# A change to a kernel

A Trainium2 kernel in raw Bass. Each change is traced through the code before it is run; then its result is given, and at the end why.

## The inputs

The reference program's inputs, by name, type and shape:

~~~text
x: float32 [32, 64, 256]
ctx_2048: float32 [32, 64, 256]
g_xattn: float32 [1]
g_ffn: float32 [1]
L0_ffn_router_weight: float32 [64, 256]
L0_ffn_gate_up_proj: float32 [64, 256, 256]
L0_ffn_down_proj: float32 [64, 256, 128]
~~~

## The kernel

This version passes the check below. Parts that the changes do not touch are left out, as marked.

~~~python
from contextlib import ExitStack
import concourse.bass as bass
from concourse import mybir
F32 = mybir.dt.float32
BF16 = mybir.dt.bfloat16
F32R = mybir.dt.float32r
I32 = mybir.dt.int32
U16 = mybir.dt.uint16
ALU = mybir.AluOpType
ACT = mybir.ActivationFunctionType
AX_X = mybir.AxisListType.X
P = 128
D = 256
B, S = 32, 64
TOK = B * S
N_HEAD = 8
HR = S // N_HEAD
TILES = TOK // P
# ... lines 19 to 22 left out
MT = D // P
SCALE = float(HR) ** -0.5
EPS = 1e-5
VC = HR + 1
VW = (HPT - 1) // 2 * 3 * VC + VC + 32
E = 64
I = 128
K8 = 8
CAP = TOK + P
MAIN = 320
ROWS_J = (P, P, MAIN - 2 * P)
NJ = len(ROWS_J)
DEST = D
ROW = DEST + E // 2
DUMMY = E * CAP
SLOTS = 8
WS = 4
# ... lines 40 to 51 stand in the diff
        self.b = b
    def tile(self, d):
        return self.b + d
    def slot(self, d):
        return (self.b + d) % PW
    def count(self, d, per_tile, extra):
        return (self.b + d) * per_tile + extra
    def slot_count(self, d, per_use, extra=0):
        return ((self.b + d) // PW + 1) * per_use + extra
    def row_slot(self, d):
        return (self.b + d) % XS
    def row_slot_count(self, d, per_use):
        return ((self.b + d) // XS + 1) * per_use
    def has(self, d):
        return 0 <= self.b + d < TILES
def need(eng, sem, value):
    if isinstance(value, int) and value <= 0:
        return
    eng.wait_ge(sem, value)
PARTS = 2
QK = PARTS * PARTS * HR
MAXR = 2 * QK
ROWS_K = MAXR + PARTS * GROUPS
def head(u, j):
    return 8 * (u // 4) + 4 * j + 2 * (u % 2) + u // 2 % 2
def group(u):
    return 4 * (u // 4) + 2 * (u % 2) + u // 2 % 2
AR = 6
def folds(t):
    return t % 3 == 2
def build(nc, x, keys, vals, g_attn, g_ffn, rwt, wexp, out, debug=None):
    with ExitStack() as ctx:
        def sb(name, shape, dt=F32):
            return ctx.enter_context(nc.sbuf_tensor(name, shape, dt))
        def sem(name):
# ... lines 87 to 93 stand in the diff
        QS = sb("QS", [P, PW, PARTS, D], F32R)
        KR = sb("KR", [P, PW, D])
        KS = sb("KS", [P, PW, PARTS, D], F32R)
        V = sb("V", [P, PW, MT, VW])
        PE_T = sb("PE_T", [P, EXP_RING, MT * D])
        MX = sb("MX", [P, 2, MT, GROUPS])
        MXR = sb("MXR", [P, 2, MT, ROWS_K], F32R)
        MXS = MXR[:, :, :, MAXR:].rearrange("p h r (a g) -> p h r a g", g=GROUPS)
        O2 = sb("O2", [P, 2 * D])
        RD = sb("RD", [P, MT * HPT])
        N = sb("N", [P, MT, HR, HPT])
        ST1 = sb("ST1", [P, PW, 6])
        MV1 = sb("MV1", [P, PW, 2])
        RS1 = sb("RS1", [P, PW, 2])
        ST2 = sb("ST2", [P, PW, 6])
        MV2 = sb("MV2", [P, PW, 2])
        RS2 = sb("RS2", [P, PW, 2])
        XN2 = sb("XN2", [P, XS, ROW])
        XT2 = sb("XT2", [P, PW, D])
        RW = sb("RW", [P, MT, E])
# ... lines 114 to 125 left out
        IDX = sb("IDX", [P, XS, K8], I32)
        TG = sb("TG", [P, 2])
        GIN = sb("GIN", [P, 2])
        IDENT = sb("IDENT", [P, P])
        UPPER = sb("UPPER", [P, P], BF16)
        ONES = sb("ONES", [P, P], BF16)
        ONESF = sb("ONESF", [E, P])
        NHALF = sb("NHALF", [P, 1])
        SELC = sb("SELC", [P, GROUPS])
        SILU0 = sb("SILU0", [P, 1])
        IOTI = sb("IOTI", [P, E], I32)
        BASE1 = sb("BASE1", [P, E])
        FILL = sb("FILL", [P, 2, ROW])
        ROWS8_I = sb("ROWS8_I", [P, TILES * K8], I32)
        ROWS8 = sb("ROWS8", [P, TILES * K8])
        BEFORE = sb("BEFORE", [P, TILES])
        PRM = sb("PRM", [P, TILES, E])
        GOES = sb("GOES", [P, TILES, E], U16)
# ... lines 144 to 150 stand in the diff
        EI_I = sb("EI_I", [E, 2], I32)
        EI = sb("EI", [E, 2])
        CNT = sb("CNT", [E, 8])
        CNI = sb("CNI", [E, 2], I32)
        NTB = sb("NTB", [E, 1], BF16)
        A1 = PE_T[0:E, 8, 0:NO]
# ... lines 157 to 164 stand in the diff
        XET = exps(0, 2 * MT, MAIN).rearrange("p (b k) m -> p b k m", k=MT)
# ... lines 166 to 172 stand in the diff
        with ExitStack() as experts:
            XE = experts.enter_context(nc.sbuf_tensor("XE", [P, SLOTS, 2, ROW], F32))
            X3 = experts.enter_context(nc.sbuf_tensor("X3", [P, SLOTS // 2, ROW], F32))
            WP = experts.enter_context(nc.sbuf_tensor("WP", [P, WS, PARTS, WCOLS], F32R))
            XTP = experts.enter_context(nc.sbuf_tensor("XTP", [P, 2, PARTS, MT, 2 * MAIN], F32R))
            HP = experts.enter_context(nc.sbuf_tensor("HP", [P, 2, PARTS, MAIN], F32R))
            experts.enter_context(nc.sbuf_tensor("GAP", [P, P], F32))
            W = experts.enter_context(nc.sbuf_tensor("W", [P, SLOTS, WCOLS], F32))
        ACC = sb("ACC", [P, AR, K8, D])
        OT = sb("OT", [P, FS, D])
        FOLDS = [t for t in range(TILES) if folds(t)]
        DIAG = sb("DIAG", [P, len(FOLDS) * K8, P])
        def fold_ps(t):
            return SC[:, t // 3 % 2, 0, 0:D]
# ... lines 187 to 191 left out
        MISC_MAX4 = bass.AP(MISC_MAX.tensor, MISC_MAX.offset, [list(MISC_MAX.ap[0]), [0, GROUPS // 2], [1, D]])
# ... lines 193 to 200 left out
        XP = ST[:, 0:MT, :]
        GU = SC[:, :, :, 0:MAIN]
# ... lines 203 to 251 left out
        held = [sem(f"held_{n}") for n in ("sp", "dve", "pool", "act")]
# ... lines 253 to 256 left out
        indexed = sem("indexed")
        tab_pe = sem("tab_pe")
        tab_dve = sem("tab_dve")
        filled = sem("filled")
        w_in = [sem(f"w_in{n}") for n in range(SLOTS)]
        xe_in = [sem(f"xe_in{n}") for n in range(SLOTS)]
        x3_in = [sem(f"x3_in{n}") for n in range(SLOTS // 2)]
        xt_ps = sem("xt_ps")
        xt_high = sem("xt_high")
        xt_low = sem("xt_low")
        w_high = sem("w_high")
        w_low = sem("w_low")
        gu_ps = sem("gu_ps")
        silu_done = sem("silu_done")
        silu_table = sem("silu_table")
        h_done = sem("h_done")
        h_high = sem("h_high")
        h_low = sem("h_low")
# ... lines 275 to 281 stand in the diff
        o_xet = sem("o_xet")
        o_gu_ps = sem("o_gu_ps")
        o_silu = sem("o_silu")
        o_h = sem("o_h")
        o_y_ps = sem("o_y_ps")
        o_weighted = sem("o_weighted")
        o_added = sem("o_added")
        acc_in = [sem(f"acc_in{n}") for n in range(AR)]
        diag = sem("diag")
        folded = sem("folded")
        summed = sem("summed")
        added = sem("added")
        pair_out = [sem(f"pair_out{n}") for n in range(2)]
        fold_out = [sem(f"fold_out{n}") for n in range(2)]
        last_out = sem("last_out")
        SP_H, DVE_H, POOL_H, ACT_H = held
        def hold(eng, own, s, value):
            if isinstance(value, int):
                need(eng, s, value)
            else:
                eng.wait_ge(s, value)
                eng.sem_inc(own, 1)
        FILLS = E // 4 + 1
        TWO_FILLS = 5
        assert SLOTS % YS == 0 and SLOTS % 4 == 0
# ... lines 307 to 313 stand in the diff
            return slice(0, 2 * P + 2 * ROWS_J[2]) if n % 2 == 0 else slice(2 * P + 2 * ROWS_J[2], 2 * MAIN)
        def own(n):
            return slice(n % 2 * MAIN, (n % 2 + 1) * MAIN)
        def chunk(n, j):
            at = j * P if n % 2 == 0 else (j * P + ROWS_J[2]) % MAIN
            return slice(at, at + ROWS_J[j])
        def more(i, n):
            return not isinstance(i, int) or i * SLOTS + n < E
        UNITS = HPT // 2
        def strips(scr, s, j):
            return scr[s].rearrange("a c (p t m) -> (a c) p t m", p=2, t=2)[:, :, j, :]
        def q_strips(eng, s):
            for j in range(2):
                for c in range(2):
                    to = QK * j + QK // 2 * c
                    eng.dma_start(QC[to:to + QK // 2, s].bitcast(F32).rearrange("r (p g) d -> r p (g d)", p=2),
# ... lines 330 to 348 left out
        def _(sp):
# ... lines 350 to 355 left out
            sp.dma_start(GIN[:, 0:1], bass.AP(g_attn.tensor, 0, [[0, P], [1, 1]])).then_inc(gates_in, 16)
            sp.dma_start(GIN[:, 1:2], bass.AP(g_ffn.tensor, 0, [[0, P], [1, 1]])).then_inc(gates_in, 16)
# ... lines 358 to 371 left out
            def k_read(T, d):
# ... lines 373 to 375 left out
                for j in range(2):
                    for at, of, n in ((0, 0, 2 * HR), (2 * HR, HR, HR), (3 * HR, 0, HR)):
                        to = QK * j + at
                        sp.dma_start(KP[to:to + n, s].bitcast(F32)
# ... lines 380 to 391 left out
            def load_weights(i, n):
                e = i * SLOTS + n
                sp.dma_start(W[:, n, :], wexp[bass.ds(e, 1)].rearrange("a p c -> (a p) c")).then_inc(w_in[n], 16)
# ... lines 395 to 410 left out
                    k_write(T, 2)
                    q_write(T, 2)
            turns(turn)
            for n in range(SLOTS):
                load_weights(0, n)
            for n in range(PW):
                uses = 16 * len(range(n, TILES, PW))
                sp.wait_ge(kr_in[n], uses)
                sp.wait_ge(k_in[n], 6 * uses)
                sp.wait_ge(q_in[n], 4 * uses)
                sp.wait_ge(v_in[n], uses)
                sp.wait_ge(k_out[n], uses)
                sp.wait_ge(q_out[n], uses)
            sp.wait_ge(st_done, HPT * TILES)
# ... lines 425 to 439 stand in the diff
                load_others(n, at)
            sp.wait_ge(tab_dve, TAB_OPS)
            at0, at1 = places(0, 0), places(0, 1)
            for n in range(XS):
                sp.wait_ge(dispatched[n], 16 * K8 * len(range(n, TILES, XS)))
            sp.wait_ge(filled, 16 * FILLS)
            load_others(0, at0)
            load_others(1, at1)
            load_first(0, at0)
            load_first(1, at1)
            for n in range(2, SLOTS):
                load_rows(0, n)
            over = sp.value_load(TAB[0:1, TAB_N - 1:TAB_N], min_val=0, max_val=NO)
            with sp.Fori(1, E // SLOTS) as i:
                for n in range(SLOTS):
                    hold(sp, SP_H, y_weighted, (i * SLOTS + n - SLOTS) * NJ + NJ)
                    hold(sp, SP_H, indexed, (i * SLOTS + n - SLOTS) * 2 + 2)
                    load_weights(i, n)
# ... lines 458 to 465 stand in the diff
                    e = sp.value_load(TAB[0:1, bass.ds(i + NO, 1)], min_val=0, max_val=E - 1)
                    hold(sp, SP_H, o_free, i + 1)
                    sp.dma_start(XE[:, 0, 0, :], x_rows[bass.ds(r, P), :]).then_inc(o_loaded, 16)
                    sp.dma_start(W[:, 0, :], wexp[bass.ds(e, 1)].rearrange("a p c -> (a p) c")
                                 ).then_inc(o_loaded, 16)
                sp.wait_ge(o_added, 16 * NO)
            for t in range(TILES):
                of = t - AR
                if of >= 0 and folds(of):
                    sp.wait_ge(folded, of // 3 + 1)
                elif of >= 0:
                    sp.wait_ge(summed, 2 * K8 * (of // 3 + 1))
                sp.dma_start(ACC[:, t % AR].rearrange("p k d -> p (k d)"),
                             y_rows[t * P * K8:(t + 1) * P * K8, :].rearrange("(p k) d -> p (k d)", k=K8)
# ... lines 480 to 486 left out
        def _(pool):
# ... lines 488 to 492 left out
            nc.gpsimd.iota(IOTI[:, :], pattern=[[CAP, E]], base=1 + P, channel_multiplier=0).then_inc(pool_const, 1)
            nc.gpsimd.memset(FILL[:, :, :], 0.0).then_inc(pool_const, 1)
            nc.gpsimd.iota(ROWS8_I[:, :].rearrange("p (t k) -> p t k", k=K8), pattern=[[P * K8, TILES], [1, K8]], base=0,
                           channel_multiplier=K8).then_inc(pool_const, 1)
            nc.gpsimd.iota(NI_I[:, :], pattern=[[1, NO]], base=0, channel_multiplier=0).then_inc(pool_const, 1)
            nc.gpsimd.iota(EI_I[:, 0:1], pattern=[[1, 1]], base=0, channel_multiplier=1).then_inc(pool_const, 1)
            nc.gpsimd.iota(EI_I[:, 1:2], pattern=[[1, 1]], base=0, channel_multiplier=CAP).then_inc(pool_const, 1)
            pool.wait_ge(pool_const, 10)
            for n in range(2):
                nc.gpsimd.iota(FILL[:, n, DEST:ROW].bitcast(U16), pattern=[[0, E]], base=TOK * K8,
                               channel_multiplier=1).then_inc(pool_const, 1)
            nc.gpsimd.affine_select(out=IDENT[:, :], in_=IDENT[:, :], compare_op=ALU.not_equal, fill=1.0, base=0,
                                    pattern=[[-1, P]], channel_multiplier=1).then_inc(pool_const, 1)
            nc.gpsimd.affine_select(out=UPPER[:, :], in_=UPPER[:, :], compare_op=ALU.is_gt, fill=0.0, base=0,
                                    pattern=[[1, P]], channel_multiplier=-1).then_inc(pool_const, 1)
            nc.gpsimd.affine_select(out=SELC[:, :], in_=SELC[:, :], compare_op=ALU.not_equal, fill=1.0, base=-MAXR,
                                    pattern=[[-1, GROUPS]], channel_multiplier=1).then_inc(pool_const, 1)
            pool.wait_ge(pool_const, 16)
            nc.gpsimd.affine_select(out=SELC[:, :], in_=SELC[:, :], compare_op=ALU.not_equal, fill=1.0,
                                    base=-MAXR - GROUPS, pattern=[[-1, GROUPS]], channel_multiplier=1
                                    ).then_inc(pool_const, 1)
            pool.wait_ge(pool_const, 17)
            def fill(n):
                if n < E // 4:
# ... lines 517 to 523 stand in the diff
                nc.gpsimd.tensor_tensor(rs[:, s, 0:1], mv[:, s, 1:2], NHALF[:, :], ALU.pow).then_inc(done, 1)
                need(pool, done, T.count(d, 2, 1))
                nc.gpsimd.tensor_scalar(rs[:, s, 1:2], mv[:, s, 0:1], rs[:, s, 0:1], -1.0, ALU.mult, ALU.mult).then_inc(done, 1)
            def key_low(T, d):
                s = T.slot(d)
                if T.has(d - PW):
                    need(pool, k_out[s], T.slot_count(d - PW, 16))
                need(pool, k_high, T.count(d, 1, 1))
                nc.gpsimd.tensor_tensor(KS[:, s, 1], KR[:, s], KS[:, s, 0].bitcast(F32), ALU.subtract
                                        ).then_inc(k_low, 1)
            def fills(T, k):
                n = 2 * T.b + k if T.b < TWO_FILLS else T.b + TWO_FILLS
                if n < FILLS and (k == 0 or T.b < TWO_FILLS):
                    pool.wait_ge(scored, UNITS * T.b + 4 * k + 1)
                    fill(n)
            def keep(T):
                if T.has(-4):
                    need(pool, ranked, T.count(-4, 1, 1))
                    nc.gpsimd.tensor_copy(GOES[:, T.b - 4], XN2[:, T.row_slot(-4), DEST:ROW].bitcast(U16)).then_inc(kept, 1)
                    nc.gpsimd.tensor_tensor(PRM[:, T.b - 4], PR[:, T.slot(-4)], MASK[:, T.slot(-4)], ALU.mult).then_inc(kept, 1)
            def dispatch(T, a, b):
                if T.has(-4):
# ... lines 546 to 549 left out
                    for k in range(a, b):
                        if k in (2, 4, 6) and T.has(-1) and T.b < TILES - 1:
                            need(pool, st_done, T.count(-1, HPT, 4 + 2 * k))
                        pool.indirect_dma_start(x_rows, bass.IndirectOffsetOnAxis(ap=IDX[:, rows, k:k + 1], axis=0),
# ... lines 554 to 587 left out
            end(TILES - 1)
            pool.wait_ge(tab_dve, TAB_OPS)
            over = pool.value_load(TAB[0:1, TAB_N - 1:TAB_N], min_val=0, max_val=NO)
            def send(i, n):
                e = i * SLOTS + n
                hold(pool, POOL_H, indexed, e * 2 + 2)
                for j in range(2):
                    hold(pool, POOL_H, y_weighted, e * NJ + (j + 1))
                    if j and more(i, n + 4):
                        hold(pool, POOL_H, xt_high, e + 5)
                    pool.indirect_dma_start(
                        y_rows, bass.IndirectOffsetOnAxis(ap=IDXE[:, n % YS, j:j + 1], axis=0),
                        Y[:, n % YS, j, :], None, bounds_check=TOK * K8 - 1, oob_is_err=False).then_inc(sent[n % YS], 16)
                if n % 2:
                    hold(pool, POOL_H, y_weighted, e * NJ + NJ)
# ... lines 603 to 610 stand in the diff
                for n in range(SLOTS):
                    send(i, n)
            for n in range(SLOTS):
                send(E // SLOTS - 1, n)
            with pool.If(over > 0):
                pool.sem_inc(o_free, 1)
                with pool.Fori(0, NO) as i:
                    hold(pool, POOL_H, o_weighted, i * 2 + 2)
                    pool.indirect_dma_start(
                        y_rows, bass.IndirectOffsetOnAxis(ap=IDXO[:, :], axis=0),
                        Y[:, 0, 0, :], None, bounds_check=TOK * K8 - 1, oob_is_err=False).then_inc(o_added, 16)
                    hold(pool, POOL_H, o_added, i * 16 + 16)
                    pool.sem_inc(o_free, 1)
        @block.vector
        def _(dve):
# ... lines 626 to 628 left out
            def ln1_stats(T, d):
# ... lines 630 to 638 left out
                nc.vector.tensor_scalar(MV1[:, s, 1:2], MV1[:, s, 1:2], EPS, None, ALU.add).then_inc(ln1, 1)
# ... lines 640 to 646 left out
            def take_max(T, u):
                need(dve, scored, T.count(0, UNITS, u + 1))
                nc.vector.tensor_reduce(MX[:, u // 4].rearrange("p r (j g) -> p j r g", j=2)[:, :, :, group(u) % 4],
                                        SC[:, u % 2, :, :].rearrange("p j (r n) -> p j r n", r=MT),
                                        axis=AX_X, op=ALU.max, negate=True).then_inc(max_done, 1)
# ... lines 652 to 658 left out
            def residual(T):
                s = T.slot(-3)
                need(dve, *o_ready(T.b - 3))
                nc.vector.scalar_tensor_tensor(out=x_at(T, -3), in0=MISC_O if T.b - 3 < O_T else END_O, scalar=TG[:, 0:1], in1=x_at(T, -3),
                                               op0=ALU.mult, op1=ALU.add).then_inc(att, 1)
                need(dve, att, T.count(-3, 4, 1))
                nc.vector.bn_stats(ST2[:, s], x_at(T, -3)).then_inc(att, 1)
            def ln2(T):
# ... lines 667 to 670 left out
                nc.vector.tensor_scalar(MV2[:, s, 1:2], MV2[:, s, 1:2], EPS, None, ALU.add).then_inc(att, 1)
            def weigh(T):
# ... lines 673 to 676 left out
                for r in range(MT):
                    inv = RD[:, r * HPT:(r + 1) * HPT]
                    nc.vector.tensor_tensor(N[:, r].rearrange("p c (g b) -> p g b c", b=2), heads[:, r * GROUPS:(r + 1) * GROUPS, :, 0:HR],
                                            bass.AP(inv.tensor, inv.offset, [list(inv.ap[0]), [2, GROUPS], [1, 2], [0, HR]]),
                                            ALU.mult).then_inc(weighed, 1)
            def positions(T):
                s = T.slot(-4)
                need(dve, *pos_ready(T.b - 4))
                nc.vector.tensor_tensor(SL[:, s], pos_ps(T.b - 4), BASE1[:, :], ALU.add).then_inc(place, 1)
            def largest(T):
                s = T.slot(-3)
                need(dve, *logits_ready(T.b - 3))
                nc.vector.tensor_reduce(NM[:, s], e_ps(T.b - 3), axis=AX_X, op=ALU.max, negate=True).then_inc(route, 1)
            def indices_of(T):
                s = T.slot(-4)
                need(dve, place, T.count(-4, 4, 1))
                nc.vector.tensor_tensor(SLM[:, s], SL[:, s], MASK[:, s], ALU.mult).then_inc(place, 1)
# ... lines 694 to 696 left out
                nc.vector.tensor_scalar(IDX[:, T.row_slot(-4)], S8[:, s], -1.0, None, ALU.add).then_inc(place, 1)
            def route_rest(T):
# ... lines 699 to 704 left out
                nc.vector.tensor_scalar(PR[:, s], EX[:, s], RSE[:, s], None, ALU.mult).then_inc(route, 1)
# ... lines 706 to 709 left out
            def route_end(T):
                s = T.slot(-3)
                need(dve, route, T.count(-3, 7, 5))
                nc.vector.tensor_scalar(MASK[:, s], REST[:, s], 0.0, None, ALU.is_lt).then_inc(route, 1)
                need(dve, route, T.count(-3, 7, 6))
                nc.vector.tensor_tensor(SEEN[:, T.slot(-2)], SEEN[:, s], MASK[:, s], ALU.add).then_inc(route, 1)
                if T.has(-3 - XS):
                    need(dve, kept, T.count(-3 - XS, 2, 1))
                nc.vector.tensor_tensor_scan(XN2[:, T.row_slot(-3), DEST:ROW].bitcast(U16), ONES[:, 0:E], MASK[:, s],
                                             BEFORE[:, T.b - 3:T.b - 2], ALU.mult, ALU.add).then_inc(ranked, 1)
            FIRST_PICKS = 2 * (TILES * K8 // 2 - (E - 2 * SLOTS))
            def order_weight(t, at):
                if not (isinstance(at, int) and at == 0):
                    need(dve, picked, at)
                nc.vector.scalar_tensor_tensor(
                    out=PICK[:, :], in0=GOES[:, bass.ds(t, 1), :].rearrange("p a e -> p (a e)"),
                    scalar=ROWS8[:, bass.ds(at, 1)], in1=PRM[:, bass.ds(t, 1), :].rearrange("p a e -> p (a e)"),
                    op0=ALU.is_equal, op1=ALU.mult, accum_out=W8[:, bass.ds(at, 1)]).then_inc(picked, 1)
# ... lines 728 to 736 left out
            def constants():
# ... lines 738 to 740 left out
                nc.vector.tensor_copy(EI[:, :], EI_I[:, :]).then_inc(dve_const, 1)
                nc.vector.tensor_copy(ROWS8[:, :], ROWS8_I[:, :]).then_inc(dve_const, 1)
                dve.wait_ge(dve_const, 7)
                nc.vector.tensor_scalar(BEFORE[:, :], ROWS8[:, :].rearrange("p (t k) -> p t k", k=K8)[:, :, 0], -1.0, None, ALU.add
# ... lines 745 to 805 left out
            weigh(Turn(t + 3 + 2))
            placed(t + 2)
            attended(t + 3)
            chosen(t + 3)
            placed(t + 3)
            n_tab = [0]
            def tab(ins, last=False):
                n_tab[0] += 1
                ins.then_inc(tab_dve, 1)
                if not last:
                    dve.wait_ge(tab_dve, n_tab[0])
            dve.wait_ge(tab_pe, 1)
            tab(nc.vector.tensor_copy(CNT[:, 0:1], SC[0:E, 0, 0, 0:1]))
            tab(nc.vector.tensor_scalar(CNT[:, 7:8], CNT[:, 0:1], float(MAIN), None, ALU.max))
# ... lines 820 to 833 stand in the diff
            tab(nc.vector.tensor_scalar(TB[:, NO:2 * NO], A1[:, :], EI[:, 0:1], None, ALU.mult))
            tab(nc.vector.tensor_scalar(TB[:, 2 * NO:2 * NO + E], IDENT[0:E, 0:E], CNT[:, 0:1], None, ALU.mult))
            tab(nc.vector.tensor_copy(TB[:, 2 * NO + E:TAB_N], CNT[:, 1:2]))
            dve.wait_ge(tab_pe, 3)
            tab(nc.vector.tensor_copy(TABF[:, :], SC[0:1, 1, 0, 0:TAB_N]))
            tab(nc.vector.tensor_scalar(TABF[:, 0:NO], TABF[:, 0:NO], float(DUMMY), None, ALU.add))
            tab(nc.vector.tensor_copy(TAB[:, :], TABF[:, :]))
            assert n_tab[0] == TAB_OPS
            over = dve.value_load(TAB[0:1, TAB_N - 1:TAB_N], min_val=0, max_val=NO)
            def low_rows(i, n):
                e = i * SLOTS + n
                need(dve, xt_high, e + 1)
                at, q = turned(n), n // 2 % 2
                nc.vector.tensor_tensor(XTP[:, q, 1, :, at], XP[:, :, 0:at.stop - at.start], XTP[:, q, 0, :, at].bitcast(F32),
# ... lines 848 to 855 left out
            for at in range(FIRST_PICKS):
                if at % K8 == 0:
                    dve.wait_ge(kept, 2 * (at // K8) + 2)
                order_weight(at // K8, at)
            def hidden(i, n):
                e, b = i * SLOTS + n, n % 2
                need(dve, silu_done, e + 1)
                if not (isinstance(i, int) and e < 2):
                    need(dve, h_high, e - 1)
                nc.vector.tensor_tensor(HT[:, b, :], GU[:, b, 1, :], SG[:, b, :], ALU.mult).then_inc(h_done, 1)
            def low_hidden(i, n):
                e, b = i * SLOTS + n, n % 2
                need(dve, h_high, e + 1)
                nc.vector.tensor_tensor(HP[:, b, 1], HT[:, b, :], HP[:, b, 0].bitcast(F32), ALU.subtract
# ... lines 870 to 886 stand in the diff
            def expert_step(i, n):
                hidden(i, n)
                pick(i, n, 0)
                if more(i, n + 2):
                    low_rows(i, n + 2)
                low_hidden(i, n)
                pick(i, n, 1)
                if more(i, n + 2):
                    low_weights(i, n + 2)
                indices(i, n)
            for n in range(2):
                low_rows(0, n)
            for n in range(SLOTS):
                expert_step(0, n)
# ... lines 901 to 906 left out
            with dve.If(over > 0):
                with dve.Fori(0, NO) as i:
                    need(dve, o_silu, i + 1)
                    nc.vector.tensor_tensor(HT[:, 0, 0:P], GU[:, 0, 1, 0:P], SG[:, 0, 0:P], ALU.mult).then_inc(o_h, 1)
                    need(dve, o_y_ps, i + 1)
                    e = dve.value_load(TAB[0:1, bass.ds(i + NO, 1)], min_val=0, max_val=E - 1)
                    dest = XE[:, 0, 0, DEST:ROW].bitcast(U16)
                    nc.vector.tensor_copy(IDXO[:, :], dest[:, bass.ds(e, 1)]).then_inc(o_weighted, 1)
                    nc.vector.tensor_copy(Y[:, 0, 0, :], YP[0]).then_inc(o_weighted, 1)
            dve.wait_ge(picked, TILES * K8)
            nc.vector.tensor_scalar(W8[:, :], W8[:, :], TG[:, 1:2], None, ALU.mult).then_inc(gated, 1)
            dve.wait_ge(gated, 1)
            def weigh_row(a, k, to, before):
# ... lines 920 to 923 left out
                nc.vector.scalar_tensor_tensor(out=OT[:, to, :], in0=ACC[:, a % AR, k, :], scalar=W8[:, a * K8 + k:a * K8 + k + 1],
                                               in1=OT[:, to, :] if k else X[:, a, :], op0=ALU.mult, op1=ALU.add
# ... lines 926 to 931 left out
            def add_fold(m):
                need(dve, fold_out[m % 2], m // 2 * 16)
                need(dve, folded, m + 1)
                nc.vector.tensor_tensor(OT[:, 4 + m % 2, :], fold_ps(3 * m + 2), X[:, 3 * m + 2, :], ALU.add).then_inc(added, 1)
# ... lines 936 to 945 left out
        def _(act):
# ... lines 947 to 994 left out
            def exps(T, u):
                for j in range(2):
                    n = 2 * u + j
                    h = HPT * (T.b - 1) + n
                    if n % 4 == 0:
                        need(act, pv_done, T.count(-1, J, n // 4 - EXP_RING // 4 + 1))
                    need(act, st_done, T.count(-1, HPT, n + 1))
                    nc.scalar.activation(PE_T[:, h % EXP_RING, :], ST[:, j, :], ACT.Exp, scale=SCALE).then_inc(exp_done, 1)
# ... lines 1003 to 1011 left out
            def select(s):
                of = SELC[MAXR:P, :]
                return (KP[MAXR:P, s].rearrange("r (p g) d -> r p g d", p=2),
                        bass.AP(of.tensor, of.offset, [list(of.ap[0]), [0, 2], [1, GROUPS], [0, D]]))
# ... lines 1016 to 1020 left out
            def turn(T):
                for u in range(UNITS):
                    if T.has(-1):
                        exps(T, u)
# ... lines 1025 to 1048 left out
            exps(T, 0)
            turned_sums(Turn(t + 2 + 2))
            normalise2(Turn(t + 1 + 3))
            exps(T, 1)
            put_max(T, -1, 1)
            copy_xt(Turn(t + 1 + 3))
            exps(T, 2)
            exps(T, 3)
            shares(Turn(t + 1 + 3))
            exps(T, 4)
            exps(T, 5)
            normalise2(Turn(t + 2 + 3))
            exps(T, 6)
            copy_xt(Turn(t + 2 + 3))
            exps(T, 7)
# ... lines 1064 to 1068 left out
            def high_rows(i, n):
                e, b = i * SLOTS + n, n % 2
                if not (isinstance(i, int) and e < 4):
# ... lines 1072 to 1075 left out
            def high_weights(i, n):
                e, w = i * SLOTS + n, n % WS
                if not (isinstance(i, int) and e < WS):
                    need(act, y_ps, e - WS + 1)
                need(act, w_in[n % SLOTS], (i + n // SLOTS) * 16 + 16)
                nc.scalar.copy(WP[:, w, 0], W[:, n % SLOTS, :]).then_inc(w_high, 1)
            def gate(i, n):
                e, b = i * SLOTS + n, n % 2
                if not (isinstance(i, int) and e < 2):
                    need(act, h_done, e - 1)
                need(act, gu_ps, e + 1)
                nc.scalar.activation(SG[:, b, :], GU[:, b, 0, :], ACT.Silu).then_inc(silu_done, 1)
            def high_hidden(i, n):
                e, b = i * SLOTS + n, n % 2
                if not (isinstance(i, int) and e < 2):
                    need(act, y_ps, e - 1)
                need(act, h_done, e + 1)
                nc.scalar.copy(HP[:, b, 0], HT[:, b, :]).then_inc(h_high, 1)
            def weighted(i, n):
# ... lines 1095 to 1104 stand in the diff
                if more(i, n + 2):
                    high_rows(i, n + 2)
                high_hidden(i, n)
                if more(i, n + 2):
                    high_weights(i, n + 2)
                if not (isinstance(i, int) and i == 0 and n == 0):
                    weighted(i, n - 1)
            nc.scalar.activation(SILU0[:, :], NHALF[:, :], ACT.Silu).then_inc(silu_table, 1)
            act.wait_ge(st_done, HPT * TILES)
            for n in range(2):
                high_weights(0, n)
            act.wait_ge(tab_dve, TAB_OPS)
            over = act.value_load(TAB[0:1, TAB_N - 1:TAB_N], min_val=0, max_val=NO)
            for n in range(2):
                high_rows(0, n)
# ... lines 1120 to 1127 left out
            with act.If(over > 0):
                with act.Fori(0, NO) as i:
# ... lines 1130 to 1133 left out
                act.wait_ge(o_added, 16 * NO)
# ... lines 1135 to 1139 left out
            def store(at, n, to, done):
                act.dma_start(out[at * P:(at + n) * P, :].rearrange("(a p) d -> p a d", p=P), OT[:, to:to + n, :]).then_inc(done, 16)
# ... lines 1142 to 1153 left out
        def _(pe):
            pe.wait_ge(pool_const, 17)
            def first_scores(T, u):
                s0 = T.slot(0)
                if T.has(0):
# ... lines 1159 to 1162 left out
                    for r in range(MT):
# ... lines 1164 to 1169 left out
            def second_scores(T, u):
                s1 = T.slot(-1)
                if T.has(-1):
# ... lines 1173 to 1181 left out
                    for j in range(2):
                        need(pe, exp_done, T.count(-1, HPT, 2 * u + j - 1))
                        for r in range(MT):
# ... lines 1185 to 1187 left out
            def sums(T, d, k):
# ... lines 1189 to 1194 left out
                for r in range(MT):
                    for u in (2 * k, 2 * k + 1):
                        for j in range(2):
                            n, g, h = head(u, j), 2 * j + u % 2, HPT * (T.b + d) + 2 * u + j
                            at = n // 2 * 3 * VC + b * VC
                            mm = nc.tensor.matmul(OX[32 * g:32 * g + 32, p * D:(p + 1) * D], V[:, s, r, at:at + 32],
                                                  PE_T[:, h % EXP_RING, r * D:(r + 1) * D],
                                                  start=(r == 0 and b == 0), stop=(r == 1 and b == 1))
                mm.then_inc(pv_done, 1)
            def turn_sums(T):
                need(pe, o_copied, T.count(-2, 1, 1))
                for r in range(MT):
# ... lines 1207 to 1210 left out
            def max_rows(T, h):
                for r in range(MT):
                    mm = nc.tensor.transpose(MISC[0:ROWS_K, r * P:(r + 1) * P], MXR[:, h, r].bitcast(F32), IDENT[:, :])
                return mm
            def logits(T):
                s, to = T.slot(-3), e_ps(T.b - 3)
                for k in range(MT):
                    mm = nc.tensor.matmul(to, XT2[:, s, k * P:(k + 1) * P], RW[:, k, :], start=(k == 0), stop=(k == MT - 1))
                return mm
            def before_it(T):
                s, to = T.slot(-3), pos_ps(T.b - 3)
                need(pe, route, T.count(-3, 7, 7))
                nc.tensor.matmul(to, UPPER[:, :], MASK[:, s], start=True, stop=False)
                return nc.tensor.matmul(to, ONES[:, :], SEEN[:, s], start=False, stop=True)
            def turned_rows(T, to):
                need(pe, norm2, T.count(-3, 1, 1))
                for k in range(MT):
                    mm = nc.tensor.transpose(to[:, k * P:(k + 1) * P], XN2[:, T.row_slot(-3), k * P:(k + 1) * P], IDENT[:, :])
                return mm
            def outputs(T, to):
                need(pe, weighed, T.count(-2, 2, 2))
                for r in range(MT):
                    mm = nc.tensor.transpose(to[:, r * P:(r + 1) * P], N[:, r].rearrange("p c n -> p (c n)"), IDENT[:, :])
# ... lines 1234 to 1321 left out
            sums(T, -1, 1)
            second_scores(T, 7)
            end_logits_of(t + 2)
            sums(T, -1, 2)
            sums(Turn(t + 3 + 2), -2, 3)
            turn_sums(Turn(t + 3 + 2))
            end_before(t + 2)
            end_outputs(t + 3)
            end_rows(t + 3)
            end_logits_of(t + 3)
            end_before(t + 3)
            last = TILES % PW
            pe.wait_ge(dve_const, 8)
            pe.wait_ge(route, 7 * TILES)
# ... lines 1336 to 1342 stand in the diff
            nc.tensor.matmul(SC[0:1, 1, 0, 0:TAB_N], ONESF[:, 0:1], TB[:, :], start=True, stop=True
                             ).then_inc(tab_pe, 1)
            pe.wait_ge(tab_dve, TAB_OPS)
# ... lines 1346 to 1352 stand in the diff
                    need(pe, xt_low, e)
                for k in range(MT):
                    for j in range(2):
                        mm = nc.tensor.transpose(XP[:, k, j * P:(j + 1) * P], XE[:, s, j, k * P:(k + 1) * P], IDENT[:, :])
                    if n % 2 == 0:
                        mm = nc.tensor.transpose(XP[:, k, 2 * P:3 * P], X3[:, s // 2, k * P:(k + 1) * P], IDENT[:, :])
                mm.then_inc(xt_ps, 1)
            def gate_up(i, n):
                e, b = i * SLOTS + n, n % 2
                need(pe, xt_low, e + 1)
                need(pe, w_low, e + 1)
                if not (isinstance(i, int) and e < 2):
                    need(pe, h_done, e - 1)
                for c in range(2):
                    steps = [(k, a) for k in range(MT) for a in PRODUCTS]
# ... lines 1368 to 1372 left out
            def down(i, n):
                e, b = i * SLOTS + n, n % 2
                need(pe, h_low, e + 1)
                if not (isinstance(i, int) and e < 1):
                    need(pe, y_weighted, e * NJ)
                for j in range(NJ):
                    for at, (ha, wa) in enumerate(PRODUCTS):
                        mm = nc.tensor.matmul(YP[j][0:ROWS_J[j]], HP[:, b, ha, chunk(n, j)], WP[:, n % WS, wa, 4 * I:],
                                              start=(at == 0), stop=(at == len(PRODUCTS) - 1))
                mm.then_inc(y_ps, 1)
            def expert_step(i, n):
# ... lines 1384 to 1386 left out
                if not (isinstance(i, int) and i == 0 and n == 0):
# ... lines 1388 to 1398 left out
            with pe.If(over > 0):
                with pe.Fori(0, NO) as i:
                    need(pe, o_loaded, i * 32 + 32)
                    for k in range(MT):
                        mm = nc.tensor.transpose(XP[:, k, 0:P], XE[:, 0, 0, k * P:(k + 1) * P], IDENT[:, :])
                    mm.then_inc(o_xt_ps, 1)
                    need(pe, o_xet, i + 1)
                    for c in range(2):
                        for k in range(MT):
                            mm = nc.tensor.matmul(GU[:, 0, c, 0:P], W[:, 0, k * 2 * I + c * I:k * 2 * I + (c + 1) * I],
                                                  XET[:, 0, k, 0:P], start=(k == 0), stop=(k == MT - 1))
# ... lines 1410 to 1423 left out
def kernel(x, ctx_2048, g_xattn, g_ffn, L0_ffn_router_weight, L0_ffn_gate_up_proj, L0_ffn_down_proj):
# ... lines 1425 to 1430 left out
    rows = tiles(x).reshape(TOK, D)
    keys = tiles(ctx_2048)
    vals = np.zeros((TILES, P, MT, VW), f)
    ctx_t = np.ascontiguousarray(ctx_2048).reshape(TILES, HPT, HR, MT, P).transpose(0, 4, 3, 1, 2)
    heads = np.ones((TILES, P, MT, HPT, VC), f)
    heads[..., :HR] = ctx_t
    pairs = vals[..., :HPT // 2 * 3 * VC].reshape(TILES, P, MT, HPT // 2, 3, VC)
    pairs[..., 0::2, :] = heads.reshape(TILES, P, MT, HPT // 2, 2, VC)
    vals[..., :HPT // 2 * 3 * VC] = pairs.reshape(TILES, P, MT, HPT // 2 * 3 * VC)
    gu = np.ascontiguousarray(L0_ffn_gate_up_proj).reshape(E, 2 * I, MT, P).transpose(0, 3, 2, 1).reshape(E, P, 4 * I)
    dn = np.ascontiguousarray(L0_ffn_down_proj).transpose(0, 2, 1)
    arrays = {
# ... lines 1443 to 1448 left out
        "experts_dram": np.ascontiguousarray(np.concatenate([gu, dn], axis=2)),
    }
    nc = bacc.Bacc("TRN2", target_bir_lowering=False, num_devices=1)
    aps = [nc.dram_tensor(n, a.shape, F32, kind="ExternalInput").ap() for n, a in arrays.items()]
    out = nc.dram_tensor("out_dram", (TOK, D), F32, kind="ExternalOutput").ap()
# ... lines 1454 to 1457 left out
~~~

## The check

Each version is built for the chip and then run in the instruction-level simulator with its race detector on. The run must end, and the outputs must be finite and agree with the reference within bounds. A version can fail by a data race, a semaphore race, a deadlock, NaN or inf, wrong values, a read of memory that it has not written, or a refusal by the build. The simulator fills memory that was never written with NaN and refuses most reads of bytes that still belong to an earlier tile.

## Change 1, to the kernel above

~~~diff
--- before.py
+++ after.py
@@ -40,12 +40,12 @@
 PRODUCTS = ((0, 0), (0, 1), (1, 0))
 FS = 7
 YS = 4
-NO = max(k * (min(TOK, TOK * K8 // k) - MAIN + P - 1) // P for k in range(1, E + 1) if TOK * K8 // k > MAIN)
+NO = max(k * (min(TOK, TOK * K8 // k) - MAIN + P - 1) // P + E - k for k in range(1, E + 1) if TOK * K8 // k > MAIN)
 WCOLS = 2 * 2 * I + D
 EXP_RING = 12
 PW = 3
 XS = 4
-TAB_OPS = 21
+TAB_OPS = 25
 TAB_N = 2 * NO + E + 1
 class Turn:
     def __init__(self, b):
@@ -87,7 +87,7 @@
             return ctx.enter_context(nc.semaphore(name))
         q_scr = nc.dram_tensor("q_scr", [PW, PARTS, HR, HPT * D], F32, kind="Internal").ap()
         k_scr = nc.dram_tensor("k_scr", [PW, PARTS, HR, HPT * D], F32, kind="Internal").ap()
-        x_rows = nc.dram_tensor("x_rows", [DUMMY + P, ROW], F32, kind="Internal").ap()
+        x_rows = nc.dram_tensor("x_rows", [DUMMY + 2 * P, ROW], F32, kind="Internal").ap()
         y_rows = nc.dram_tensor("y_rows", [TOK * K8 + P, D], F32, kind="Internal").ap()
         X = sb("X", [P, TILES, D])
         XN = sb("XN", [P, PW, D])
@@ -144,7 +144,7 @@
         W8 = sb("W8", [P, TILES * K8])
         PICK = sb("PICK", [P, E])
         IDXE = sb("IDXE", [P, YS, 2], I32)
-        IDX3 = sb("IDX3", [P, 2, 1], I32)
+        IDX3 = sb("IDX3", [P, SLOTS // 2, 1], I32)
         IDXO = sb("IDXO", [P, 1], I32)
         NI_I = sb("NI_I", [E, NO], I32)
         NI = sb("NI", [E, NO])
@@ -157,8 +157,8 @@
         A2 = PE_T[0:E, 8, NO:2 * NO]
         RB = PE_T[0:E, 9, 0:NO]
         TB = PE_T[0:E, 10, 0:TAB_N]
-        TABF = PE_T[0:1, 11, 0:TAB_N]
-        TAB = PE_T[0:1, 10, 0:TAB_N].bitcast(I32)
+        TABF = PE_T[0:1, 10, 0:TAB_N]
+        TAB = PE_T[0:1, 11, 0:TAB_N].bitcast(I32)
         EXPS = PE_T.rearrange("p a b -> p (a b)")
         def exps(at, n, d):
             return EXPS[:, at:at + n * d].rearrange("p (n d) -> p n d", d=d)
@@ -166,7 +166,7 @@
         SG = exps(2 * MT * MAIN, 2, MAIN)
         HT = exps(2 * MT * MAIN + 2 * MAIN, 2, MAIN)
         Y = exps(2 * MT * MAIN + 4 * MAIN, 2 * YS, D).rearrange("p (b j) d -> p b j d", j=2)
-        Y3 = exps(2 * MT * MAIN + 4 * MAIN + 2 * YS * D, 2, D)
+        Y3 = exps(2 * MT * MAIN + 4 * MAIN + 2 * YS * D, SLOTS // 2, D)
         with ExitStack() as attention:
             QC = attention.enter_context(nc.sbuf_tensor("QC", [P, PW, GROUPS, D], F32R))
             KP = attention.enter_context(nc.sbuf_tensor("KP", [P, PW, HPT, D], F32R))
@@ -275,7 +275,7 @@
         y_ps = sem("y_ps")
         y_weighted = sem("y_weighted")
         sent = [sem(f"sent{n}") for n in range(YS)]
-        sent3 = [sem(f"sent3{n}") for n in range(2)]
+        sent3 = [sem(f"sent3{n}") for n in range(SLOTS // 2)]
         o_free = sem("o_free")
         o_loaded = sem("o_loaded")
         o_xt_ps = sem("o_xt_ps")
@@ -307,7 +307,7 @@
         def sent_up_to(i, n):
             return sent[n % YS], (i * (SLOTS // YS) + (n // YS + 1)) * 32
         def sent3_up_to(i, n):
-            return sent3[n // 2 % 2], (i * (SLOTS // 4) + (n // 4 + 1)) * 16
+            return sent3[n // 2 % (SLOTS // 2)], (i + n // SLOTS + 1) * 16
         def half(n):
             return slice(n % 2 * ROWS_J[2], (n % 2 + 1) * ROWS_J[2])
         def turned(n):
@@ -425,15 +425,15 @@
             def places(i, n):
                 e = i * SLOTS + n
                 count = sp.value_load(TAB[0:1, bass.ds(e + 2 * NO, 1)], min_val=0, max_val=TOK)
-                def row(behind):
-                    at = e * CAP + (count - behind) * (count > behind) if behind else e * CAP + count
-                    return sp.snap(at).with_bounds(min_val=0, max_val=DUMMY - P)
-                return [row(behind) for behind in (0, P, P + ROWS_J[2])]
+                last = DUMMY + (count + (e * CAP - P - DUMMY)) * (count > P - 1)
+                others = e * CAP + (count - P - ROWS_J[2]) * (count > P + ROWS_J[2])
+                return (sp.snap(last).with_bounds(min_val=0, max_val=DUMMY),
+                        sp.snap(others).with_bounds(min_val=0, max_val=DUMMY - P))
             def load_first(n, at):
-                for j in range(2):
-                    sp.dma_start(XE[:, n, j, :], x_rows[bass.ds(at[j], P), :]).then_inc(xe_in[n], 16)
+                sp.dma_start(XE[:, n].rearrange("p j d -> p (j d)"),
+                             x_rows[bass.ds(at[0], 2 * P), :].rearrange("(p j) d -> p (j d)", j=2)).then_inc(xe_in[n], 16)
             def load_others(n, at):
-                sp.dma_start(X3[half(n), n // 2, :], x_rows[bass.ds(at[2], ROWS_J[2]), :]).then_inc(x3_in[n // 2], 16)
+                sp.dma_start(X3[half(n), n // 2, :], x_rows[bass.ds(at[1], ROWS_J[2]), :]).then_inc(x3_in[n // 2], 16)
             def load_rows(i, n):
                 at = places(i, n)
                 load_first(n, at)
@@ -458,8 +458,8 @@
                     load_rows(i, n)
             for n in range(YS):
                 sp.wait_ge(sent[n], 32 * E // YS)
-            for n in range(2):
-                sp.wait_ge(sent3[n], 16 * E // 4)
+            for n in range(SLOTS // 2):
+                sp.wait_ge(sent3[n], 16 * E // SLOTS)
             with sp.If(over > 0):
                 with sp.Fori(0, NO) as i:
                     r = sp.value_load(TAB[0:1, bass.ds(i, 1)], min_val=0, max_val=DUMMY)
@@ -517,7 +517,8 @@
                     to = bass.AP(x_rows.tensor, 4 * n * CAP * ROW, [[2 * ROW, P // 2], [CAP * ROW, 4], [1, 2 * ROW]])
                     of = bass.AP(FILL[:, :, :].tensor, 0, [[2 * ROW, P // 2], [0, 4], [1, 2 * ROW]])
                     return pool.dma_start(to, of).then_inc(filled, 16)
-                return pool.dma_start(x_rows[DUMMY:DUMMY + P, :], FILL[:, 0, :]).then_inc(filled, 16)
+                return pool.dma_start(x_rows[DUMMY:DUMMY + 2 * P, :].rearrange("(p j) d -> p (j d)", j=2),
+                                      FILL[:, :, :].rearrange("p j d -> p (j d)")).then_inc(filled, 16)
             def deviation(T, d, mv, rs, ready, per_tile, done):
                 s = T.slot(d)
                 need(pool, ready, T.count(d, per_tile, per_tile))
@@ -603,8 +604,8 @@
                     if more(i, n + 4):
                         hold(pool, POOL_H, w_high, e + 5)
                     pool.indirect_dma_start(
-                        y_rows, bass.IndirectOffsetOnAxis(ap=IDX3[:, n // 2 % 2, :], axis=0),
-                        Y3[:, n // 2 % 2, :], None, bounds_check=TOK * K8 - 1, oob_is_err=False).then_inc(sent3[n // 2 % 2], 16)
+                        y_rows, bass.IndirectOffsetOnAxis(ap=IDX3[:, n // 2, :], axis=0),
+                        Y3[:, n // 2, :], None, bounds_check=TOK * K8 - 1, oob_is_err=False).then_inc(sent3[n // 2], 16)
             for n in range(SLOTS):
                 send(0, n)
             with pool.Fori(1, E // SLOTS - 1) as i:
@@ -820,14 +821,18 @@
             tab(nc.vector.tensor_scalar(CNI[:, 0:1], CNT[:, 7:8], float(P - 1 - MAIN), None, ALU.add))
             tab(nc.vector.tensor_scalar(CNI[:, 1:2], CNI[:, 0:1], 7, None, ALU.arith_shift_right))
             tab(nc.vector.tensor_copy(CNT[:, 1:2], CNI[:, 1:2]))
-            tab(nc.vector.tensor_copy(NTB[:, :], CNI[:, 1:2]))
+            tab(nc.vector.tensor_scalar(CNT[:, 5:6], CNT[:, 0:1], float(P), None, ALU.is_lt))
+            tab(nc.vector.tensor_scalar(CNT[:, 6:7], CNT[:, 0:1], 0.0, CNT[:, 5:6], ALU.is_gt, ALU.mult))
+            tab(nc.vector.tensor_tensor(CNT[:, 1:2], CNT[:, 1:2], CNT[:, 6:7], ALU.add))
+            tab(nc.vector.tensor_copy(NTB[:, :], CNT[:, 1:2]))
+            tab(nc.vector.tensor_scalar(CNT[:, 5:6], CNT[:, 5:6], float(MAIN), None, ALU.mult))
+            tab(nc.vector.tensor_scalar(CNT[:, 4:5], CNT[:, 0:1], EI[:, 1:2], CNT[:, 5:6], ALU.add, ALU.add))
             dve.wait_ge(tab_pe, 2)
             tab(nc.vector.tensor_copy(CNT[:, 2:3], SC[0:E, 0, 1, 0:1]))
             tab(nc.vector.tensor_tensor(CNT[:, 3:4], CNT[:, 2:3], CNT[:, 1:2], ALU.add))
             tab(nc.vector.tensor_scalar(A1[:, :], NI[:, :], CNT[:, 2:3], None, ALU.is_ge))
             tab(nc.vector.tensor_scalar(A2[:, :], NI[:, :], CNT[:, 3:4], None, ALU.is_lt))
             tab(nc.vector.tensor_tensor(A1[:, :], A1[:, :], A2[:, :], ALU.mult))
-            tab(nc.vector.tensor_tensor(CNT[:, 4:5], CNT[:, 0:1], EI[:, 1:2], ALU.add))
             tab(nc.vector.tensor_scalar(RB[:, :], NI[:, :], CNT[:, 2:3], float(-P), ALU.subtract, ALU.mult))
             tab(nc.vector.tensor_scalar(RB[:, :], RB[:, :], CNT[:, 4:5], float(-MAIN - DUMMY), ALU.add, ALU.add))
             tab(nc.vector.tensor_tensor(TB[:, 0:NO], RB[:, :], A1[:, :], ALU.mult))
@@ -870,17 +875,17 @@
                                         ).then_inc(h_low, 1)
             def indices(i, n):
                 e, s = i * SLOTS + n, n % SLOTS
-                need(dve, xe_in[s], i * 32 + 32)
+                need(dve, xe_in[s], i * 16 + 16)
                 need(dve, x3_in[s // 2], i * 32 + 32)
                 if not (isinstance(i, int) and e < YS):
                     need(dve, *sent_up_to(i, n - YS))
                 dest = XE[:, s, :, DEST:ROW].bitcast(U16)
                 nc.vector.tensor_copy(IDXE[:, n % YS, :], dest[:, 0:2, bass.ds(e, 1)]
                                       .rearrange("p j a -> p (j a)")).then_inc(indexed, 1)
-                if not (isinstance(i, int) and e < 4):
-                    need(dve, *sent3_up_to(i, n - 4))
+                if not (isinstance(i, int) and e < SLOTS):
+                    need(dve, *sent3_up_to(i, n - SLOTS))
                 dest = X3[half(n), s // 2, DEST:ROW].bitcast(U16)
-                nc.vector.tensor_copy(IDX3[half(n), n // 2 % 2, :], dest[:, bass.ds(e, 1)]).then_inc(indexed, 1)
+                nc.vector.tensor_copy(IDX3[half(n), n // 2, :], dest[:, bass.ds(e, 1)]).then_inc(indexed, 1)
             def pick(i, n, a):
                 if not isinstance(i, int):
                     order_weight(i * 2 + (FIRST_PICKS - 2 * SLOTS) // K8 + n // 4, i * (2 * SLOTS) + FIRST_PICKS - 2 * SLOTS + n * 2 + a)
@@ -1095,10 +1100,12 @@
                 e, b = i * SLOTS + n, n % 2
                 need(act, y_ps, e + 1)
                 for j in range(NJ):
-                    if not (isinstance(i, int) and e < 4):
-                        need(act, *(sent_up_to(i, n - YS) if j < 2 else sent3_up_to(i, n - 4)))
+                    if j < 2 and not (isinstance(i, int) and e < YS):
+                        need(act, *sent_up_to(i, n - YS))
+                    if j == 2 and not (isinstance(i, int) and e < SLOTS):
+                        need(act, *sent3_up_to(i, n - SLOTS))
                     r = slice(0, P) if j < 2 else half(n)
-                    to = Y[:, n % YS, j, :] if j < 2 else Y3[r, n // 2 % 2, :]
+                    to = Y[:, n % YS, j, :] if j < 2 else Y3[r, n % SLOTS // 2, :]
                     nc.scalar.copy(to, YP[j][0:ROWS_J[j]]).then_inc(y_weighted, 1)
             def expert_step(i, n):
                 gate(i, n)
@@ -1336,7 +1343,7 @@
             pe.wait_ge(place, 4 * TILES)
             nc.tensor.matmul(SC[0:E, 0, 0, 0:1], SEEN[:, last], ONES[:, 0:1], start=True, stop=True
                              ).then_inc(tab_pe, 1)
-            pe.wait_ge(tab_dve, 6)
+            pe.wait_ge(tab_dve, 9)
             nc.tensor.matmul(SC[0:E, 0, 1, 0:1], UPPER[0:E, 0:E], NTB[:, :], start=True, stop=True
                              ).then_inc(tab_pe, 1)
             pe.wait_ge(tab_dve, TAB_OPS - 3)
@@ -1346,7 +1353,7 @@
             over = pe.value_load(TAB[0:1, TAB_N - 1:TAB_N], min_val=0, max_val=NO)
             def rows_t(i, n):
                 e, s = i * SLOTS + n, n % SLOTS
-                need(pe, xe_in[s], (i + n // SLOTS) * 32 + 32)
+                need(pe, xe_in[s], (i + n // SLOTS) * 16 + 16)
                 if n % 2 == 0:
                     need(pe, x3_in[s // 2], (i + n // SLOTS) * 32 + 32)
                 if not (isinstance(i, int) and e < 1):
~~~

### Trace

1. Hunks in order.
   - Constants: `NO` gains `+ E - k`, and `TAB_OPS` goes from 21 to 25. `TAB_N`, `NI`, `NI_I`, A1/A2/RB/TB grow with `NO`.
   - `x_rows` gains P rows after DUMMY.
   - `IDX3`, `Y3` and `sent3` go from 2 slots to SLOTS // 2 = 4.
   - `TABF` moves to PE_T slot 10, `TAB` to slot 11.
   - `sent3_up_to` has new arithmetic.
   - SP: `places` returns two offsets; `load_first` is one DMA of 2P rows; the final `sent3` waits change.
   - Pool: the dummy fill covers 2P rows; `send` indexes `n // 2`.
   - DVE: the table gets new CNT columns 5 and 6 and moves CNT4; `indices` has new waits.
   - ACT: `weighted` has new waits and slots.
   - PE: the `tab_dve` wait goes from 6 to 9; `rows_t` waits for 16 per load.

2. `NO`. For k = 8: 8*(2048-320+127)//128 = 115, plus 56, is 171. k = 7 gives 101+57 = 158, k = 9 gives 114+55 = 169, k = 10 gives 112+54 = 166. So NO = 171 and TAB_N = 342+64+1 = 407. Does everything fit? A2 ends at 342 and TB at 407, both within a 512-float slot. The table matmul writes 407 fp32 columns; the Trainium skill's PSUM page allows 512 per bank. The declaration of SC is left out, but `GU = SC[:, :, :, 0:MAIN]` takes a part of it. `NI` and `NI_I` add 56*4*2 = 448 bytes per partition and IDX3 8. The full SBUF total cannot be formed because declarations are left out.

3. Is 171 enough? An overflowing expert needs ceil((c-320)/128) tiles, and each expert with 0 < c < 128 needs one. With k overflowing experts the sum is bounded by the floor expression, or by one more where `TOK * K8 // k` rounds down, and at most E-k are small. The bound holds, and `value_load(... max_val=NO)` agrees.

4. Row geometry. `IOTI` has base 1+P and `IDX` subtracts 1, so expert e's tokens occupy e*CAP+128 to e*CAP+127+count, and `fill` writes e*CAP to e*CAP+127. New first offset: for count > 127 it is e*CAP+count-128, for 256 rows, ending at e*CAP+count+127, which is the last token.
   - count 128: rows 0..255, tokens 128..255, all covered.
   - count 256: rows 128..383, exactly the tokens; others at 64..127 are fill rows.
   - count 320: rows 192..447, others 128..191, exact.
   - count 150: rows 22..277; others at 0..63, all fill.

   The lowest row is e*CAP, so nothing unwritten is read on this path.

5. For count < 128 the offset is DUMMY, with 256 rows to DUMMY+255. Who writes them? `x_rows[DUMMY:DUMMY + 2 * P, :]` from `FILL[:, :, :]`, as P partitions of 2 rows. FILL's index for both j is 16384+p, beyond `bounds_check=TOK * K8 - 1` = 16383, so those scatters are skipped. `sp.wait_ge(filled, 16 * FILLS)` with FILLS = 17 precedes the loads; the number of fills is unchanged. The bound DUMMY plus 2P equals the new tensor end.

6. The small expert's tokens must then go through overflow. Take count = 50, e = 3: max(50,320)-193 = 127, shifted by 7 is 0; CNT5 = 1, CNT6 = 1, CNT1 = 1. CNT5 becomes 320 and CNT4 = 50+e*CAP+320. RB = -128*(i-CNT2)+CNT4-320-DUMMY, so the table row after DUMMY is added is e*CAP+50. Its 128 rows reach e*CAP+177, which holds tokens 128..177; the earlier ones are fill. For count 400: tiles = (400-193)>>7 = 1, row e*CAP+80, rows 80..207; the main path takes 208..527. Exact. For count 0, CNT6 = 0 and no tile is listed. All values stay far below 2^24.

7. Count of `tab` calls: CNT0, CNT7, CNI0, CNI1, CNT1 (5); lt, gt, add, NTB (9); times MAIN, CNT4 (11); CNT2, CNT3, A1, A2, A1 (16); RB twice, TB (19); TB, TB, TB (22); TABF twice, TAB (25). The total is 25, as asserted. PE's wait for 9 covers `NTB`, and TAB_OPS-3 = 22 covers the last TB write. The scalar operands are fp32 [E,1] on the data's own partitions, and two pointer scalars share a dtype, which the skill's Vector page requires. `tab` waits after every operation but the one marked last, so same-engine reads are ordered.

8. Does `TABF` in slot 10 overwrite TB partition 0 too early? The matmul reading TB increments `tab_pe` to 3, and `dve.wait_ge(tab_pe, 3)` precedes the copy into TABF. TAB in slot 11 is written from it last. Closed.

9. Overlay: XET 0..1279, SG to 1919, HT to 2559, Y to 4607, Y3 now 4608..5631. Slot 11 starts at 5632, so TAB survives, where slot 10 would not have. The first ACT write into Y3 follows `act.wait_ge(tab_dve, TAB_OPS)`, after the last read of TABF.

10. `load_first` puts row 2p+j at partition p, slot j. Does anything still assume row j*P+p? The transpose of `XE[:, s, j, ...]` makes column p of block j; `chunk` picks that block; `Y[:, ., j, :]` and `IDXE` from `dest[:, 0:2, ...]` use the same (p, j). The permutation is consistent. One DMA adds 16: `indices` waits i*16+16 and `rows_t` (i + n // SLOTS)*16+16. Trip 0: 16; trip 3: 64; trip 7: 128. Reuse of XE is held by `indexed` and `y_weighted`, unchanged.

11. `sent3`: `send` for n = 1, 3, 5, 7 uses slots 0..3, once per round. In `indices` and `weighted`, n-8 gives slot n//2 and value i*16; round 1 waits for 16, round 7 for 112. `weighted(i, -1)`: slot `-1 % 8 // 2` = 3; -9//2 % 4 = 3; value (i-2+1)*16 = (i-1)*16. At i = 1 it is 0, right because expert 7 is the first user; at i = 7 it is 96, the sends of rounds 0..5. The intermediate i-2 is -1 at i = 1 if lowered literally; the sum returns to 0. Final waits: 16*64//8 = 128, eight sends per slot.

12. Could the wider ring lose the order between the scatter and the next writer? Each half's ACT copy and each half's DVE index copy waits for the full count of the previous pair's scatter. The next scatter of that pair follows `indexed` and `y_weighted`, so at most one increment is in flight per semaphore. With Y, `e < YS` keeps the old limit 4. No cycle: each wait is eight experts back, where it was four.

13. Register arithmetic in `places`: count + (e*CAP - P - DUMMY) is negative before DUMMY is added. The previous form also made a negative difference, but multiplied it by zero when negative. Here it is used; 32-bit wraparound gives the right sum. How the builder lowers it is not printed, so this stays a small residual risk.

14. Overflow loop: `o_loaded` reaches 32*171 = 5472, `o_added` 2736; inactive trips read DUMMY and weight 0. Start is `o_free` after all sends, and SP waits for every `sent` and `sent3` first. Main scatters of small experts skip every row, so no y row has two writers.

15. Weighing: geometry, table count, overlay and ring waits all close. The riskiest new access is Y3 over slot 10, closed by `act.wait_ge(tab_dve, TAB_OPS)` together with `TAB` in slot 11. What remains is the SBUF total and the signed register expression. The forecast is a pass.

Verdict before the run: it passes the check (chance of passing: 84 in 100).

### Result

The version passed the check. It also gave the right result on a Trainium2 chip.

## Why change 1 passed

A near version failed with a data race:

~~~text
RaceCondition: Single-core race (core 0)
WRITE(PE_T) without proper synchronization with prior op READ(PE_T) which is SP_sequencer instruction #375, but this WRITE is only synchronized with SP_sequencer instructions through #367.
Prior Instruction I-875 :  SP TensorLoad out=[R[SP_tmp_load_PE_T_868]] in=[dt.int32@PE_T_set:R[SP_tmp_873][[6144, 1], [1, 1]], dt.int32@PE_T_set:R[SP_tpb_base_hi][[6144, 1], [1, 1]]] 
Current Instruction I-5879 : ACT TensorCopy out=[dt.float32@PE_T_set+5376:[[6144, 64], [1, 256]]] in=[dt.float32@OX_set:[[512, 64], [1, 256]]]  update:S[y_weighted]++1
~~~

From that version to this one:

~~~diff
--- before.py
+++ after.py
@@ -158,6 +158,6 @@
         RB = PE_T[0:E, 9, 0:NO]
         TB = PE_T[0:E, 10, 0:TAB_N]
-        TABF = PE_T[0:1, 11, 0:TAB_N]
-        TAB = PE_T[0:1, 10, 0:TAB_N].bitcast(I32)
+        TABF = PE_T[0:1, 10, 0:TAB_N]
+        TAB = PE_T[0:1, 11, 0:TAB_N].bitcast(I32)
         EXPS = PE_T.rearrange("p a b -> p (a b)")
         def exps(at, n, d):
~~~

The riskiest place is the enlarged `Y3`, which shares `PE_T` with the offset table. `Y3` starts at float 4608 and now has `SLOTS // 2` = 4 rows of 256, so it ends at 5631. Slot 10 of `PE_T` spans 5120 to 5631. Slot 11 starts at 5632, so a 407-entry `TAB` there ends at 6038, inside the 6144-float row. In the kernel before the change `Y3` had two rows and ended at 5119, which protected `TAB` in slot 10.

The near version kept `TAB` in slot 10. Its message names an ACT copy of 256 floats on 64 partitions at `PE_T_set+5376`, which is row 3 of `Y3`, over table entries 256 to 406. The prior operation is an SP `TensorLoad` of `int32@PE_T_set`, likely the count load at `bass.ds(e + 2 * NO, 1)` in `places`, entries 342 to 405. ACT's write was ordered with SP only through #367, and the load is #375. No wait printed in `weighted` covers SP's table reads for later experts, which SP makes ahead of ACT.

The rule comes from the code's offsets and the message: a table read throughout the expert loop must lie outside the buffers that loop writes. `TAB = PE_T[0:1, 11, 0:TAB_N].bitcast(I32)` does that. `TABF` may take slot 10, because ACT writes `Y3` only after `act.wait_ge(tab_dve, TAB_OPS)`.

The trace in hindsight. The forecast was right. Step 9 decided it: it placed `Y3` at 4608 to 5631, saw that slot 11 starts at 5632, and said slot 10 would not have survived, which the near run shows. Recounts agree: `NO` 171, `TAB_N` 407, 25 `tab` calls, `NTB` ninth, `sent3` ending at 128, `o_loaded` 5472. One clause of step 7 is false, without effect: it speaks of an operation marked last, but no printed `tab` call passes `last=True`, so DVE waits after all 25. The SBUF total and the SC shape in step 2 rested on left-out declarations; the build settles the fit. Step 13's signed register expression rested on unseen lowering; the simulator and chip runs passed, and they must have used the negative sum, which counts from 128 tokens on, because the 16384 picks average 256 per expert. Whether an expert with fewer than 128 tokens occurred, which would read at `DUMMY`, is not printed.

To carry over. When a buffer overlaid on shared memory gains slots, recompute its end offset and check every table still read at run time in that memory, placing it past the new end or ordering its last read before the new writes.
